# A change to a kernel

A Trainium2 kernel in raw Bass. Each change is traced through the code before it is run; then its result is given, and at the end why.

## The inputs

From the reference program:

~~~python
kernel_name = 'mk_adaln_ffn_d1_seqx_r8_1b29ed'
~~~

The reference program's inputs, by name, type and shape:

~~~text
x: float32 [128, 32, 128]
condB_tauraws: float32 [128]
cond_256: float32 [128, 32]
condB_bn2: float32 [128]
cond_1024: float32 [128, 128]
L0_cond_tau_ctx: float32 []
L0_cond_Wg: float32 [128, 256]
L0_cond_bg: float32 [128]
L0_cond_Wn1: float32 [32, 128]
L0_cond_bn1: float32 [32]
L0_cond_Wsoma: float32 [128, 128]
L0_cond_bsoma: float32 [128]
L0_cond_Wtemp: float32 [128, 128]
L0_cond_btemp: float32 [128]
L0_cond_Wout: float32 [128, 128]
L0_cond_gamma: float32 [128]
L0_cond_beta: float32 [128]
L0_ffn_w_router: float32 [128]
L0_ffn_W1: float32 [128, 512]
L0_ffn_b1: float32 [512]
L0_ffn_W2: float32 [512, 128]
L0_ffn_b2: float32 [128]
~~~

## The kernel

This version passes the check below. Parts that the changes do not touch are left out, as marked.

~~~python
from contextlib import ExitStack
import concourse.bass as bass
from concourse import mybir
P = 128
B, T, E, D, F, HN = 128, 32, 128, 128, 512, 32
# ... lines 6 to 19 stand in the diff
NF = F // P
BANK = 512
SLOT = 2 * BANK
NSLOT = 4
OW = E + 2
NP = 3
# ... lines 26 to 28 left out
F32 = mybir.dt.float32
F32R = mybir.dt.float32r
# ... lines 31 to 50 stand in the diff
    out, n = [], 0
    for i, step in enumerate(a):
        out.append(step)
        while n < len(b) and start + (end - start) * (n + 0.5) / len(b) <= (i + 1) / len(a):
# ... lines 55 to 68 stand in the diff
RING = [(s, i) for s in STEPS if s[0] in READERS for i in range(2 if s[0] == "state" else 1)]
USE = {u: n for n, u in enumerate(RING)}
def filled(step, i=0):
    return USE[step, i] // NSLOT + 1
def reads_before(step, i=0):
    n = USE[step, i]
# ... lines 75 to 80 stand in the diff
        def sb(name, shape, dt=F32):
            return ctx.enter_context(nc.sbuf_tensor(name, shape, dt))
# ... lines 83 to 85 left out
        ident = sb("ident", [P, P])
        ones = sb("ones", [P, P])
# ... lines 88 to 94 left out
        w1_sb = sb("w1_sb", [P, F])
        w2_sb = sb("w2_sb", [P, NF, E])
        turned_w = sb("turned_w", [P, 3 * P + HN])
        wgx_t, wgc_t, wsoma_t = (turned_w[:, i * P:(i + 1) * P] for i in range(3))
        wn1_t = turned_w[:, 3 * P:3 * P + HN]
        wn2_t = sb("wn2_t", [HN, D])
        wtemp_t = sb("wtemp_t", [P, E])
        wout_t = sb("wout_t", [P, OW])
        bg, bsoma, btemp = sb("bg", [P, 1]), sb("bsoma", [P, 1]), sb("btemp", [P, 1])
        bn1, bn2 = sb("bn1", [HN, 1]), sb("bn2", [P, 1])
        gamma_c, beta_c, router = sb("gamma_c", [P, 1]), sb("beta_c", [P, 1]), sb("router", [P, 1])
        b1_c = sb("b1_c", [P, NF])
        gamma_r, beta_r, b2_r = sb("gamma_r", [P, E]), sb("beta_r", [P, E]), sb("b2_r", [P, E])
# ... lines 108 to 113 stand in the diff
        blend_w = sb("blend_w", [P, E])
        decayed_hi, decayed_lo = sb("decayed_hi", [P, L, E], F32R), sb("decayed_lo", [P, L, E], F32R)
        powers = sb("powers", [P, L + 1])
        tail_row = sb("tail_row", [P, BT, T])
        tail = sb("tail", [P, D])
        rw = sb("rw", [P, 2])
# ... lines 120 to 130 stand in the diff
        state = sb("state", [P, BT, QT, E])
        carried = sb("carried", [P, 2, BR, L])
        prod = sb("prod", [P, NP, SLOT])
        prod_res = sb("prod_res", [P, NT, E])
        o_sb = sb("o_sb", [P, 2, NT, OW])
        stats = sb("stats", [P, NT, 6])
        small = sb("small", [P, 10, NT])
        score = sb("score", [P, T])
        score_b = sb("score_b", [P, T])
        compared = sb("compared", [P, 2, T, T], BF16)
        gt, eq = compared[:, 0], compared[:, 1]
# ... lines 142 to 148 stand in the diff
        down = sb("down", [P, NS, E])
        h1 = o_sb[0:HN].rearrange("p i n w -> p i (n w)")[:, :, 0:COLS]
        decayed = state[:, :, :, :].rearrange("p b n e -> p (b n) e")
        x_in = [sem(f"x_in{r}") for r in range(R)]
        wa_in, ba_in, tau_in, wb_in, rest_in = (sem(n) for n in ("wa_in", "ba_in", "tau_in", "wb_in", "rest_in"))
        own_pool, own_dve = sem("own_pool"), sem("own_dve")
# ... lines 155 to 161 left out
        gated_done, split_done = sem("gated_done"), sem("split_done")
        hi_done = sem("hi_done")
        acc_done = sem("acc_done")
        sg_done = sem("sg_done")
        var_done, std_done = sem("var_done"), sem("std_done")
        norm_done = sem("norm_done")
        score_done, sig_done = sem("score_done"), sem("sig_done")
# ... lines 169 to 195 stand in the diff
            return r * L + i
# ... lines 197 to 211 stand in the diff
                         allow_slow_non_contiguous=True).then_inc(rest_in, 16)
            sp.dma_start(gamma_r[:, :], row(gamma)).then_inc(rest_in, 16)
            sp.dma_start(beta_r[:, :], row(beta)).then_inc(rest_in, 16)
            sp.dma_start(b2_r[:, :], row(b_2)).then_inc(rest_in, 16)
# ... lines 216 to 222 stand in the diff
            nc.gpsimd.memset(ident[:, :], 0.0).then_inc(own_pool, 1)
            nc.gpsimd.memset(ones[:, :], 1.0).then_inc(own_pool, 1)
# ... lines 225 to 237 left out
            nc.gpsimd.affine_select(out=before[:, :, :], in_=before[:, :, :], compare_op=ALU.is_ge, fill=0.0,
                                    base=-1, pattern=[[1, T], [-1, T]], channel_multiplier=0).then_inc(consts, 1)
            pool.wait_ge(rest_in, REST)
            for step in STEPS:
# ... lines 242 to 279 stand in the diff
                             (btemp[:, :], col(b_temp)), (gamma_c[:, :], col(gamma)), (beta_c[:, :], col(beta)),
                             (router[:, :], col(w_router))):
                act.dma_start(dst, src).then_inc(wb_in, 16)
            for step in STEPS:
# ... lines 284 to 323 stand in the diff
                elif kind == "carry":
                    if r >= 2 and k == 0:
                        act.wait_ge(acc_done, sums_to(r - 1, 0))
# ... lines 327 to 336 stand in the diff
                        act.wait_ge(res_done, r - 1)
                        act.wait_ge(full(last), filled(last))
                    src = slot(step).rearrange("p (h n) -> p h n", h=2)[:, :, 0:2 * OW]
# ... lines 340 to 367 stand in the diff
            own = [0]
            def settled():
                own[0] += 1
                return own[0]
# ... lines 372 to 375 left out
            for step in STEPS:
                kind, r, k = step
                if kind in ("turn_a", "turn_b", "turn_c", "turn_d", "nat", "unit", "down", "scatter"):
                    dve.wait_ge(full(step), filled(step))
# ... lines 380 to 385 stand in the diff
                    nc.vector.reciprocal(alphas[:, :], tau_s[:, :]).then_inc(own_dve, 1)
                    dve.wait_ge(own_dve, settled())
                    nc.vector.tensor_copy(ctx_decay, alpha_ctx.to_broadcast([P, COLS])).then_inc(own_dve, 1)
                    dve.wait_ge(own_dve, settled())
# ... lines 390 to 398 left out
                elif kind == "alpha":
# ... lines 400 to 410 left out
                    nc.vector.tensor_scalar(sexp[:, :], sexp[:, :], srec[:, :], None, ALU.mult).then_inc(tabled, 1)
                    dve.wait_ge(wb_in, WB)
                    nc.vector.tensor_tensor(rw[:, 0:1], gamma_c[:, :], router[:, :], ALU.mult)
                    nc.vector.tensor_tensor(rw[:, 1:2], beta_c[:, :], router[:, :], ALU.mult).then_inc(tabled, 1)
# ... lines 415 to 427 stand in the diff
                                            ALU.subtract).then_inc(tabled, 1)
                elif kind == "turn_d":
                    nc.vector.tensor_copy(wout_t[:, E:E + 2], slot(step)[:, 0:2]).then_inc(read(step), 1)
                    nc.vector.tensor_copy(rsum[:, :], slot(step)[:, 2:4]).then_inc(read(step), 1)
# ... lines 432 to 442 stand in the diff
                    if r >= 2:
                        last = ("unit", r - 2, LAGS[-1])
# ... lines 445 to 465 stand in the diff
                        nc.vector.tensor_tensor(
                            state[:, 2 * i:2 * i + 2].rearrange("p b n e -> p (b n) e"),
                            slot(step, i).rearrange("p (n e) -> p n e", e=E),
                            blend_w[:, None, :].to_broadcast([P, 2 * QT, E]), ALU.mult).then_inc(read(step, i), 1)
                elif kind == "unit":
                    dve.wait_ge(gated_done, r + 1)
                    if k:
                        n = r * (L - 1) + LAGS.index(k) - 1
# ... lines 474 to 487 stand in the diff
                    for n in range(k * QT, (k + 1) * QT):
                        last = nc.vector.bn_stats(stats[:, n, :], o_sb[:, r % 2, n, 0:E])
# ... lines 490 to 497 stand in the diff
                    dve.wait_ge(own_dve, settled())
                    nc.vector.tensor_tensor(s[2], s[1], s[1], ALU.mult).then_inc(own_dve, 1)
                    dve.wait_ge(own_dve, settled())
                    nc.vector.scalar_tensor_tensor(out=s[4], in0=s[2], scalar=E / 4.0, in1=s[3],
                                                   op0=ALU.mult, op1=ALU.add).then_inc(own_dve, 1)
                    dve.wait_ge(own_dve, settled())
# ... lines 504 to 519 stand in the diff
                    nc.vector.transpose(score_b[:, :], score[:, :]).then_inc(own_dve, 1)
                    dve.wait_ge(own_dve, settled())
# ... lines 522 to 526 left out
                elif kind == "rank":
# ... lines 528 to 532 left out
                    dve.wait_ge(own_dve, settled())
                    nc.vector.tensor_reduce(rank_b[:, :], gt[:, :, :], AX_X, ALU.add).then_inc(own_dve, 1)
                    dve.wait_ge(own_dve, settled())
# ... lines 536 to 561 stand in the diff
            for step in STEPS:
                kind, r, k = step
                if kind not in READERS:
                    continue
                for i in range(2 if kind == "state" else 1):
# ... lines 567 to 573 stand in the diff
                    for i, w in enumerate((wg_in[:, 0:E], wg_in[:, E:2 * E], wsoma_in[:, :])):
                        nc.tensor.transpose(dst[:, i * P:(i + 1) * P], w, ident[:, :])
                    nc.tensor.transpose(dst[:, 3 * P:3 * P + HN], wn1_in[:, :], ident[0:HN, 0:HN])
                    last = nc.tensor.transpose(dst[0:HN, BANK:BANK + P], wn2_in[:, :], ident[:, :])
# ... lines 578 to 586 left out
                elif kind == "turn_d":
                    pe.wait_ge(tabled, 2)
                    nc.tensor.matmul(dst[:, 0:2], wout_in[:, :], rw[:, :], start=True, stop=True)
# ... lines 590 to 608 stand in the diff
                        last = nc.tensor.matmul(dst[:, half], wn2_t[:, :], h1[:, r % 2, half], start=True, stop=True)
# ... lines 610 to 622 stand in the diff
                            rows = slice(b * T, b * T + L)
                            to = slot(step, b // 2)[:, b % 2 * BANK + n * E:][:, 0:E]
                            last = nc.tensor.matmul(to, mod_nat[rows, q % 2, n, :], gated_nat[rows, q % 2, n, :],
# ... lines 626 to 629 left out
                elif kind == "carry":
                    for i in range(2):
                        pe.wait_ge(read(("state", r, k), i), reads_after(("state", r, k), i))
                    for n in range(QT):
                        for b in range(BT):
                            i = n * BT + b
                            last = nc.tensor.matmul(dst[:, i * L:(i + 1) * L], state[:, b, n, :],
                                                    powers[:, 1:L + 1], start=True, stop=True)
# ... lines 638 to 688 stand in the diff
                                                start=True, stop=True)
                last.then_inc(full(step), 1)
# ... lines 691 to 712 left out
~~~

## The check

Each version is built for the chip and then run in the instruction-level simulator with its race detector on. The run must end, and the outputs must be finite and agree with the reference within bounds. A version can fail by a data race, a semaphore race, a deadlock, NaN or inf, wrong values, a read of memory that it has not written, or a refusal by the build. The simulator fills memory that was never written with NaN and refuses most reads of bytes that still belong to an earlier tile.

## Change 1, to the kernel above

~~~diff
--- before.py
+++ after.py
@@ -6,14 +6,17 @@
 TOPK = T // 2
 L = T // 2
 NCH = T // L
-R = 4
-BR = B // R
-COLS = BR * T
 BT = P // T
-NT = COLS // P
 QT = 4
-NQ = NT // QT
 BQ = BT * QT
+QUADS = (1, 2, 2, 2, 1)
+BEFORE = tuple(sum(QUADS[:r]) for r in range(len(QUADS) + 1))
+R = len(QUADS)
+assert BEFORE[R] * BQ == B
+NQ = max(QUADS)
+NT = NQ * QT
+COLS = NT * P
+BR = NQ * BQ
 SEL = BT * TOPK
 NSEL = NT * SEL
 NS = NSEL // P
@@ -31,20 +34,29 @@
 BF16 = mybir.dt.bfloat16
 REST = 6 * 16
 WB = 7 * 16
-def stage_a(r0, r1):
-    both = (r0, r1)
-    return ([("xt", r, 0) for r in both] + [("context", r, 0) for r in both]
-            + [(kind, r, 0) for r in both for kind in ("soma", "h1")]
-            + [(kind, r, 0) for r in both for kind in ("wg", "mod")])
+def tiles(r):
+    return QUADS[r] * QT
+def per_quad(kind, r):
+    return [(kind, r, k) for k in range(QUADS[r])]
+def stage_a(r):
+    return [("xt", r, 0), ("context", r, 0), ("soma", r, 0), ("h1", r, 0), ("wg", r, 0), ("mod", r, 0)]
 def unit(r, *lags):
     return [("unit", r, lag) for lag in lags]
 def stage_b(r):
-    return ([("split", r, 0), ("nat", r, 0)] + unit(r, 0, 12, 1, 15) + [("state", r, 0)] + unit(r, 2, 13)
-            + [("nat", r, 1)] + unit(r, 3, 14) + [("carry", r, 0)] + unit(r, 4, 11) + [("state", r, 1)]
-            + unit(r, 5, 10, 6) + [("carry", r, 1)] + unit(r, 9, 7, 8) + [("sum", r, 0)])
+    last = QUADS[r] - 1
+    steps = [("split", r, 0), ("nat", r, 0)] + unit(r, 0, 12, 1, 15) + [("state", r, 0)] + unit(r, 2, 13)
+    if last:
+        steps += [("nat", r, 1)]
+    steps += unit(r, 3, 14) + [("carry", r, 0)] + unit(r, 4, 11)
+    if last:
+        steps += [("state", r, 1)]
+    steps += unit(r, 5, 10, 6)
+    if last:
+        steps += [("carry", r, 1)]
+    return steps + unit(r, 9, 7, 8) + [("sum", r, 0)]
 def stage_c1(r):
-    return [("gate", r, 0), ("out", r, 0), ("out", r, 1), ("var", r, 0), ("score", r, 0), ("rank", r, 0),
-            ("normed", r, 0), ("rank", r, 1), ("pick", r, 0)]
+    return ([("gate", r, 0)] + per_quad("out", r) + [("var", r, 0), ("score", r, 0), ("rank", r, 0),
+            ("normed", r, 0), ("rank", r, 1), ("pick", r, 0), ("residual", r, 0)])
 def stage_c2(r):
     return [("gather", r, 0), ("up", r, 0), ("up", r, 1), ("down", r, 0), ("scatter", r, 0)]
 def merged(a, b, start=0.0, end=1.0):
@@ -55,14 +67,16 @@
             out.append(b[n])
             n += 1
     return out + b[n:]
-FIRST = stage_a(0, 1)
-STEPS = ([("turn_a", 0, 0)] + FIRST[:2] + [("turn_b", 0, 0)] + FIRST[2:5] + [("alpha", 0, 0)] + FIRST[5:]
-         + [("turn_c", 0, 0), ("turn_d", 0, 0)]
-         + merged(stage_b(0), stage_a(2, 3))
-         + merged(stage_b(1), stage_c1(0), 0.2, 1.0)
-         + merged(merged(stage_b(2), stage_c2(0), 0.0, 0.5), stage_c1(1), 0.2, 1.0)
-         + merged(merged(stage_b(3), stage_c2(1), 0.0, 0.5), stage_c1(2), 0.2, 1.0)
-         + merged(stage_c2(2), stage_c1(3), 0.0, 1.0) + stage_c2(3))
+STEPS = ([("turn_a", 0, 0), ("xt", 0, 0), ("decay", 0, 0), ("context", 0, 0), ("soma", 0, 0), ("h1", 0, 0),
+          ("turn_b", 0, 0), ("xt", 1, 0), ("alpha", 0, 0), ("wg", 0, 0), ("turn_c", 0, 0), ("mod", 0, 0),
+          ("tables", 0, 0), ("context", 1, 0), ("turn_d", 0, 0)]
+         + merged(stage_b(0), stage_a(1)[2:] + stage_a(2))
+         + merged(stage_b(1), stage_a(3) + stage_a(4) + stage_c1(0), 0.0, 1.0)
+         + merged(stage_b(2), stage_c2(0) + stage_c1(1) + stage_c2(1), 0.0, 1.0)
+         + merged(stage_b(3), stage_c1(2) + stage_c2(2), 0.1, 1.0)
+         + merged(stage_b(4), stage_c1(3) + stage_c2(3), 0.1, 1.0)
+         + stage_c1(4) + stage_c2(4))
+QUAD = [(r, k) for r in range(R) for k in range(QUADS[r])]
 READERS = {"turn_a": 2, "turn_b": 2, "turn_c": 2, "turn_d": 2, "xt": 1, "soma": 1, "h1": 1, "wg": 1, "mod": 1,
            "nat": 2, "state": 1, "carry": 1, "unit": 1, "gate": 1, "out": 1, "gather": 2, "up": 2, "down": 1,
            "scatter": 1}
@@ -75,6 +89,9 @@
     return sum(READERS[s[0]] for s, _ in RING[n % NSLOT:n:NSLOT])
 def reads_after(step, i=0):
     return reads_before(step, i) + READERS[step[0]]
+H1_LAST = {r % 2: r for kind, r, k in STEPS if kind == "mod"}
+assert all(STEPS.index(("mod", r, 0)) < STEPS.index(("out", p, 0)) for p, r in H1_LAST.items())
+assert max(STEPS.index(("context", r, 0)) for r in range(R)) < STEPS.index(("rank", 0, 0))
 def adaln_ffn(nc, x, tau_raws, w_n2, b_n2, blend, tau_ctx, w_g, b_g, w_n1, b_n1, w_soma, b_soma,
               w_temp, b_temp, w_out, gamma, beta, w_router, w_1, b_1, w_2, b_2, out):
     with ExitStack() as ctx:
@@ -108,6 +125,7 @@
         taus = sb("taus", [P, 2])
         tau_e, tau_s, alphas = sb("tau_e", [P, 2]), sb("tau_s", [P, 2]), sb("alphas", [P, 2])
         alpha, alpha_ctx = alphas[:, 0:1], alphas[:, 1:2]
+        warm = sb("warm", [P, 1])
         smax, ssum, srec = sb("smax", [P, 1]), sb("ssum", [P, 1]), sb("srec", [P, 1])
         sexp = sb("sexp", [P, P])
         blend_t = sb("blend_t", [P, P])
@@ -120,11 +138,11 @@
         rsum = sb("rsum", [P, 2])
         rank_of = sb("rank_of", [P, SEL])
         before = sb("before", [P, T, T], BF16)
-        x_nat = sb("x_nat", [P, R, NT, E])
-        x_t = sb("x_t", [P, R, COLS])
-        ctx_acc = sb("ctx_acc", [P, R, COLS])
-        gm = sb("gm", [P, R, 2, COLS])
-        soma = sb("soma", [P, R, COLS])
+        x_nat = sb("x_nat", [P, B // BT, E])
+        x_t = sb("x_t", [P, B * T])
+        ctx_acc = sb("ctx_acc", [P, B * T])
+        gm = sb("gm", [P, 2 * B * T])
+        soma = sb("soma", [P, B * T])
         mod_hi, mod_lo = sb("mod_hi", [P, 2, COLS], F32R), sb("mod_lo", [P, 2, COLS], F32R)
         mod_nat = sb("mod_nat", [P, 2, QT, D])
         gated_nat = sb("gated_nat", [P, 2, QT, E])
@@ -142,7 +160,7 @@
         ctx_decay = compared[:, :, :, :].rearrange("p i t u -> p (i t u)").bitcast(F32)
         rank_b = sb("rank_b", [P, T])
         rank_n = sb("rank_n", [P, T])
-        weight = sb("weight", [P, NT])
+        weight = sb("weight", [P, 2, NT])
         pick = sb("pick", [P, NT, SEL])
         pick_t = sb("pick_t", [P, NS, P])
         hid_t = sb("hid_t", [P, NSEL])
@@ -169,27 +187,38 @@
         pick_done = sem("pick_done")
         res_done, xb_done = sem("res_done"), sem("xb_done")
         y_out = sem("y_out")
-        x_dram = x.rearrange("b t e -> (b t) e").rearrange("(r n p) e -> r p n e", p=P, n=NT)
-        y_dram = out.rearrange("b t e -> (b t) e").rearrange("(r n p) e -> r p n e", p=P, n=NT)
+        x_dram = x.rearrange("b t e -> (b t) e").rearrange("(n p) e -> p n e", p=P)
+        y_dram = out.rearrange("b t e -> (b t) e").rearrange("(n p) e -> p n e", p=P)
         def col(v):
             return v.rearrange("(p o) -> p o", o=1)
         def row(v):
             return v.rearrange("(o n) -> o n", o=1).to_broadcast([P, v.shape[0]])
         def slot(step, i=0):
             return ring[:, USE[step, i] % NSLOT, :]
+        def cols_of(step):
+            return slot(step)[:, 0:tiles(step[1]) * P]
         def full(step, i=0):
             return slot_full[USE[step, i] % NSLOT]
         def read(step, i=0):
             return slot_read[USE[step, i] % NSLOT]
-        gated = gm[:, :, 0, :]
-        sig = gm[:, :, 1, :]
-        inner = gm[:, :, :, :].rearrange("p r m n -> p r (m n)")
-        def lagged(buf, lag, shift=0):
+        def tiles_of(buf, r):
+            return buf[:, BEFORE[r] * QT:BEFORE[r + 1] * QT]
+        def part(buf, r, first=0, last=None):
+            last = tiles(r) * P if last is None else last
+            return buf[:, BEFORE[r] * BANK + first:BEFORE[r] * BANK + last]
+        def gated(r):
+            return gm[:, 2 * BEFORE[r] * BANK:][:, 0:QUADS[r] * BANK]
+        def sig(r):
+            return gm[:, (2 * BEFORE[r] + QUADS[r]) * BANK:][:, 0:QUADS[r] * BANK]
+        def inner(r, first, last):
+            return gm[:, 2 * BEFORE[r] * BANK + first:2 * BEFORE[r] * BANK + last]
+        def lagged(buf, r, lag, shift=0):
             t0 = shift * lag
-            return buf.rearrange("p (h b t) -> p h t b", h=2, t=L)[:, :, t0:t0 + L - lag, :]
-        def in_slot(buf, lag):
-            n = (L - lag) * NCH * BR // 2
-            return buf.rearrange("p (h n) -> p h n", h=2)[:, :, 0:n].rearrange("p h (t b) -> p h t b", t=L - lag)
+            return buf.rearrange("p (h b t) -> p h t b", h=QUADS[r], t=L)[:, :, t0:t0 + L - lag, :]
+        def in_slot(buf, r, lag):
+            n = (L - lag) * NCH * BQ
+            return buf[:, 0:QUADS[r] * BANK].rearrange("p (h n) -> p h n", h=QUADS[r])[:, :, 0:n].rearrange(
+                "p h (t b) -> p h t b", t=L - lag)
         LAGS = [k for kind, r, k in STEPS if kind == "unit" and r == 0]
         assert LAGS[0] == 0
         def sums_to(r, i):
@@ -197,15 +226,16 @@
         block = ctx.enter_context(nc.Block())
         @block.sync
         def _(sp):
-            sp.dma_start(x_nat[:, 0], x_dram[0]).then_inc(x_in[0], 16)
+            sp.dma_start(tiles_of(x_nat, 0), tiles_of(x_dram, 0)).then_inc(x_in[0], 16)
             sp.dma_start(wn1_in[:, :], w_n1).then_inc(wa_in, 16)
             sp.dma_start(wn2_in[:, :], w_n2).then_inc(wa_in, 16)
             sp.dma_start(taus[:, 1:2], tau_ctx.to_broadcast([P, 1])).then_inc(tau_in, 16)
-            sp.dma_start(x_nat[:, 1], x_dram[1]).then_inc(x_in[1], 16)
+            sp.dma_start(tiles_of(x_nat, 1), tiles_of(x_dram, 1)).then_inc(x_in[1], 16)
             sp.dma_start(bg[:, :], col(b_g)).then_inc(ba_in, 16)
             sp.dma_start(bn2[:, :], col(b_n2)).then_inc(ba_in, 16)
-            sp.dma_start(x_nat[:, 2], x_dram[2]).then_inc(x_in[2], 16)
-            sp.dma_start(x_nat[:, 3], x_dram[3]).then_inc(x_in[3], 16)
+            sp.dma_start(tiles_of(x_nat, 2), tiles_of(x_dram, 2)).then_inc(x_in[2], 16)
+            sp.dma_start(tiles_of(x_nat, 3), tiles_of(x_dram, 3)).then_inc(x_in[3], 16)
+            sp.dma_start(tiles_of(x_nat, 4), tiles_of(x_dram, 4)).then_inc(x_in[4], 16)
             sp.dma_start(w1_sb[:, :], w_1).then_inc(rest_in, 16)
             sp.dma_start(w2_sb[:, :, :], w_2.rearrange("(k p) e -> p k e", p=P)).then_inc(rest_in, 16)
             sp.dma_start(b1_c[:, :], b_1.rearrange("(k p) -> p k", p=P),
@@ -216,7 +246,7 @@
             for r in range(R):
                 step = ("scatter", r, 0)
                 sp.wait_ge(read(step), reads_after(step))
-                sp.dma_start(y_dram[r], x_nat[:, r]).then_inc(y_out, 16)
+                sp.dma_start(tiles_of(y_dram, r), tiles_of(x_nat, r)).then_inc(y_out, 16)
             sp.wait_ge(y_out, R * 16)
         @block.gpsimd
         def _(pool):
@@ -242,38 +272,39 @@
                 kind, r, k = step
                 if kind == "xt":
                     pool.wait_ge(read(step), reads_after(step))
-                    nc.gpsimd.tensor_tensor(x_nat[:, r], x_nat[:, r], beta_r[:, None, :].to_broadcast([P, NT, E]),
+                    x_r = tiles_of(x_nat, r)
+                    nc.gpsimd.tensor_tensor(x_r, x_r, beta_r[:, None, :].to_broadcast([P, tiles(r), E]),
                                             ALU.add).then_inc(xb_done, 1)
                 elif kind == "unit" and k > 0:
                     i = LAGS.index(k)
                     n = r * (L - 1) + i - 1
-                    dst = lagged(ctx_acc[:, r, :], k, shift=1)
+                    dst = lagged(part(ctx_acc, r), r, k, shift=1)
                     pool.wait_ge(read(step), reads_after(step))
                     if i > 1:
                         pool.wait_ge(acc_done, sums_to(r, i - 1))
-                    nc.gpsimd.tensor_tensor(dst, dst, in_slot(prod[:, n % NP, :], k), ALU.add).then_inc(acc_done, 1)
+                    nc.gpsimd.tensor_tensor(dst, dst, in_slot(prod[:, n % NP, :], r, k), ALU.add).then_inc(acc_done, 1)
                 elif kind == "sum":
-                    for q in range(NQ):
+                    for q in range(QUADS[r]):
                         pool.wait_ge(read(("carry", r, q)), reads_after(("carry", r, q)))
                     pool.wait_ge(acc_done, sums_to(r, L - 1))
-                    dst = ctx_acc[:, r, :].rearrange("p (b t) -> p b t", t=T)[:, :, L:]
-                    nc.gpsimd.tensor_tensor(dst, dst, carried[:, r % 2], ALU.add).then_inc(acc_done, 1)
-                elif kind == "pick":
-                    pool.wait_ge(norm_done, (r + 1) * NT)
+                    dst = part(ctx_acc, r).rearrange("p (b t) -> p b t", t=T)[:, :, L:]
+                    nc.gpsimd.tensor_tensor(dst, dst, carried[:, r % 2, 0:QUADS[r] * BQ], ALU.add).then_inc(acc_done, 1)
+                elif kind == "residual":
+                    pool.wait_ge(norm_done, BEFORE[r + 1] * QT)
                     if r:
                         pool.wait_ge(res_done, r)
-                    nc.gpsimd.tensor_tensor(prod_res[:, :, :], o_sb[:, r % 2, :, 0:E],
-                                            gamma_r[:, None, :].to_broadcast([P, NT, E]),
+                    nc.gpsimd.tensor_tensor(prod_res[:, 0:tiles(r), :], o_sb[:, r % 2, 0:tiles(r), 0:E],
+                                            gamma_r[:, None, :].to_broadcast([P, tiles(r), E]),
                                             ALU.mult).then_inc(own_pool, 1)
                     pool.wait_ge(own_pool, 6 + r)
                     pool.wait_ge(xb_done, r + 1)
-                    nc.gpsimd.tensor_tensor(x_nat[:, r], x_nat[:, r], prod_res[:, :, :],
+                    nc.gpsimd.tensor_tensor(tiles_of(x_nat, r), tiles_of(x_nat, r), prod_res[:, 0:tiles(r), :],
                                             ALU.add).then_inc(res_done, 1)
         @block.scalar
         def _(act):
             act.dma_start(wg_in[:, :], w_g).then_inc(wa_in, 16)
+            act.dma_start(taus[:, 0:1], col(tau_raws)).then_inc(tau_in, 16)
             act.dma_start(wsoma_in[:, :], w_soma).then_inc(wa_in, 16)
-            act.dma_start(taus[:, 0:1], col(tau_raws)).then_inc(tau_in, 16)
             act.dma_start(bsoma[:, :], col(b_soma)).then_inc(ba_in, 16)
             act.dma_start(bn1[:, :], col(b_n1)).then_inc(ba_in, 16)
             for dst, src in ((blend_in[:, :], blend), (wtemp_in[:, :], w_temp), (wout_in[:, :], w_out),
@@ -284,40 +315,42 @@
                 kind, r, k = step
                 if kind in ("xt", "soma", "h1", "wg", "mod", "nat", "carry", "gate", "out", "gather", "up"):
                     act.wait_ge(full(step), filled(step))
-                if kind == "turn_a":
+                if kind == "decay":
                     act.wait_ge(tau_in, 2 * 16)
                     nc.scalar.activation(tau_e[:, :], taus[:, :], ACT.Exp).then_inc(exped, 1)
+                    act.wait_ge(ba_in, 4 * 16)
                 elif kind == "turn_b":
                     act.wait_ge(alphas_done, 2)
                     nc.scalar.activation(sexp[:, :], blend_t[:, :], ACT.Exp, bias=smax[:, :],
                                          accum_out=ssum[:, :]).then_inc(exped, 1)
-                    act.wait_ge(ba_in, 4 * 16)
                 elif kind == "turn_d":
                     act.wait_ge(wb_in, WB)
                 elif kind == "xt":
-                    nc.scalar.activation(x_t[:, r, :], slot(step), ACT.Copy).then_inc(read(step), 1)
+                    nc.scalar.activation(part(x_t, r), cols_of(step), ACT.Copy).then_inc(read(step), 1)
                 elif kind == "soma":
-                    nc.scalar.activation(soma[:, r, :], slot(step), ACT.Gelu, bias=bsoma[:, :]).then_inc(read(step), 1)
+                    nc.scalar.activation(part(soma, r), cols_of(step), ACT.Gelu,
+                                         bias=bsoma[:, :]).then_inc(read(step), 1)
                 elif kind == "h1":
                     if r >= 2:
                         last = ("mod", r - 2, 0)
                         act.wait_ge(full(last), filled(last))
-                    nc.scalar.activation(h1[:, r % 2, :], slot(step)[0:HN, :], ACT.Gelu,
+                    nc.scalar.activation(h1[:, r % 2, 0:tiles(r) * P], cols_of(step)[0:HN], ACT.Gelu,
                                          bias=bn1[:, :]).then_inc(read(step), 1)
                 elif kind == "wg":
-                    nc.scalar.activation(gated[:, r, :], slot(step), ACT.Sigmoid, bias=bg[:, :]).then_inc(read(step), 1)
+                    nc.scalar.activation(gated(r), cols_of(step), ACT.Sigmoid, bias=bg[:, :]).then_inc(read(step), 1)
                 elif kind == "mod":
-                    nc.scalar.activation(sig[:, r, :], slot(step), ACT.Sigmoid, bias=bn2[:, :]).then_inc(read(step), 1)
+                    nc.scalar.activation(sig(r), cols_of(step), ACT.Sigmoid, bias=bn2[:, :]).then_inc(read(step), 1)
                 elif kind == "split":
                     act.wait_ge(read(("mod", r, 0)), reads_after(("mod", r, 0)))
                     if r >= 2:
                         last = ("unit", r - 2, LAGS[-1])
                         act.wait_ge(full(last), filled(last))
-                    nc.scalar.activation(mod_hi[:, r % 2, :], sig[:, r, :], ACT.Copy, bias=0.5).then_inc(hi_done, 1)
+                    nc.scalar.activation(mod_hi[:, r % 2, 0:tiles(r) * P], sig(r), ACT.Copy,
+                                         bias=0.5).then_inc(hi_done, 1)
                 elif kind == "nat":
-                    q = r * NQ + k
+                    q = BEFORE[r] + k
                     if q >= 2:
-                        last = ("state", (q - 2) // NQ, (q - 2) % NQ)
+                        last = ("state", *QUAD[q - 2])
                         act.wait_ge(full(last, 1), filled(last, 1))
                     nc.scalar.activation(gated_nat[:, q % 2, :, :].rearrange("p n e -> p (n e)"),
                                          slot(step)[:, BANK:], ACT.Copy).then_inc(read(step), 1)
@@ -327,10 +360,11 @@
                     dst = carried[:, r % 2, k * BQ:(k + 1) * BQ, :].rearrange("p b t -> p (b t)")
                     nc.scalar.activation(dst, slot(step)[:, 0:BQ * L], ACT.Copy).then_inc(read(step), 1)
                 elif kind == "gate":
-                    nc.scalar.activation(x_t[:, r, :], slot(step), ACT.Sigmoid, bias=btemp[:, :]).then_inc(read(step), 1)
+                    nc.scalar.activation(part(x_t, r), cols_of(step), ACT.Sigmoid,
+                                         bias=btemp[:, :]).then_inc(read(step), 1)
                 elif kind == "out":
                     if r < 2 and k == 0:
-                        last = ("mod", r + 2, 0)
+                        last = ("mod", H1_LAST[r], 0)
                         act.wait_ge(full(last), filled(last))
                     elif k == 0:
                         last = ("gather", r - 2, 0)
@@ -340,28 +374,31 @@
                     dst = o_sb[:, r % 2, k * QT:(k + 1) * QT, :].rearrange("p (h n) w -> p h (n w)", h=2)
                     nc.scalar.activation(dst, src, ACT.Copy).then_inc(read(step), 1)
                 elif kind == "var":
+                    nc.scalar.activation(warm[:, :], ones[:, 0:1], ACT.Sqrt)
                     act.wait_ge(var_done, r + 1)
-                    nc.scalar.activation(small[:, 6, :], small[:, 5, :], ACT.Sqrt).then_inc(std_done, 1)
-                elif kind == "score":
+                    nc.scalar.activation(small[:, 6, 0:tiles(r)], small[:, 5, 0:tiles(r)], ACT.Sqrt).then_inc(std_done, 1)
+                elif kind == "normed":
                     act.wait_ge(score_done, r + 1)
-                    nc.scalar.activation(small[:, 9, :], score[:, 0:NT], ACT.Sigmoid).then_inc(sig_done, 1)
-                elif kind == "normed":
-                    for n in range(NT):
+                    for n in range(tiles(r)):
                         nc.scalar.activation(o_sb[:, r % 2, n, 0:E], o_sb[:, r % 2, n, 0:E], ACT.Identity,
                                              bias=small[:, 8, n:n + 1],
                                              scale=small[:, 7, n:n + 1]).then_inc(norm_done, 1)
+                    nc.scalar.activation(small[:, 9, 0:tiles(r)], score[:, 0:tiles(r)], ACT.Tanh,
+                                         scale=0.5).then_inc(sig_done, 1)
                 elif kind == "gather":
-                    nc.scalar.activation(hid_t[:, :], slot(step)[:, 0:BANK], ACT.Identity, bias=beta_c[:, :],
+                    nc.scalar.activation(hid_t[:, 0:tiles(r) * SEL], slot(step)[:, 0:tiles(r) * SEL], ACT.Identity, bias=beta_c[:, :],
                                          scale=gamma_c[:, :]).then_inc(read(step), 1)
-                    nc.scalar.activation(pick_t[:, :, :].rearrange("p n k -> p (n k)"), slot(step)[:, BANK:],
+                    nc.scalar.activation(pick_t[:, 0:tiles(r) // 2, :].rearrange("p n k -> p (n k)"),
+                                         slot(step)[:, BANK:BANK + tiles(r) // 2 * P],
                                          ACT.Copy).then_inc(read(step), 1)
                 elif kind == "up":
                     if r == 0 and k == 0:
                         act.wait_ge(rest_in, REST)
+                    n_sel = tiles(r) * SEL
                     for i in range(2):
                         f = 2 * k + i
-                        nc.scalar.activation(inner[:, r, f * NSEL:(f + 1) * NSEL],
-                                             slot(step)[:, i * BANK:(i + 1) * BANK], ACT.Gelu_apprx_tanh,
+                        nc.scalar.activation(inner(r, f * n_sel, (f + 1) * n_sel),
+                                             slot(step)[:, i * BANK:i * BANK + n_sel], ACT.Gelu_apprx_tanh,
                                              bias=b1_c[:, f:f + 1]).then_inc(read(step), 1)
         @block.vector
         def _(dve):
@@ -380,6 +417,7 @@
                 if kind == "turn_a":
                     nc.vector.tensor_copy(turned_w[:, :], slot(step)[:, 0:3 * P + HN]).then_inc(read(step), 1)
                     nc.vector.tensor_copy(wn2_t[:, :], slot(step)[0:HN, BANK:BANK + P]).then_inc(read(step), 1)
+                elif kind == "decay":
                     dve.wait_ge(exped, 1)
                     nc.vector.tensor_scalar(tau_s[:, :], tau_e[:, :], 1.0, None, ALU.add).then_inc(own_dve, 1)
                     dve.wait_ge(own_dve, settled())
@@ -415,13 +453,13 @@
                 elif kind == "turn_c":
                     nc.vector.tensor_copy(blend_w[:, :], slot(step)[:, 0:P]).then_inc(read(step), 1)
                     nc.vector.tensor_copy(tail[:, :], slot(step)[:, P:2 * P]).then_inc(read(step), 1)
-                    dve.wait_ge(read(step), reads_after(step))
-                    nc.vector.tensor_copy(decayed[:, 0, :], blend_w[:, :]).then_inc(own_dve, 1)
-                    dve.wait_ge(own_dve, settled())
-                    for lag in range(1, L):
-                        nc.vector.tensor_scalar(decayed[:, lag, :], decayed[:, lag - 1, :], alpha, None,
-                                                ALU.mult).then_inc(own_dve, 1)
-                        dve.wait_ge(own_dve, settled())
+                elif kind == "tables":
+                    turned = ("turn_c", 0, 0)
+                    dve.wait_ge(read(turned), reads_after(turned))
+                    nc.vector.tensor_tensor(decayed, blend_w[:, None, :].to_broadcast([P, L, E]),
+                                            powers[:, 0:L, None].to_broadcast([P, L, E]),
+                                            ALU.mult).then_inc(own_dve, 1)
+                    dve.wait_ge(own_dve, settled())
                     nc.vector.tensor_copy(decayed_hi[:, :, :], decayed).then_inc(own_dve, 1)
                     dve.wait_ge(own_dve, settled())
                     nc.vector.tensor_tensor(decayed_lo[:, :, :], decayed, decayed_hi[:, :, :].bitcast(F32),
@@ -432,11 +470,11 @@
                 elif kind == "context":
                     dve.wait_ge(alphas_done, 1)
                     dve.wait_ge(read(("xt", r, 0)), reads_after(("xt", r, 0)))
-                    nc.vector.tensor_tensor_scan(ctx_acc[:, r, :], ctx_decay, x_t[:, r, :], 0.0, ALU.mult,
+                    nc.vector.tensor_tensor_scan(part(ctx_acc, r), ctx_decay[:, 0:tiles(r) * P], part(x_t, r), 0.0, ALU.mult,
                                                  ALU.add).then_inc(ctx_done, 1)
                 elif kind == "wg":
                     dve.wait_ge(read(step), reads_after(step))
-                    nc.vector.tensor_tensor(gated[:, r, :], gated[:, r, :], x_t[:, r, :],
+                    nc.vector.tensor_tensor(gated(r), gated(r), part(x_t, r),
                                             ALU.mult).then_inc(gated_done, 1)
                 elif kind == "split":
                     dve.wait_ge(read(("mod", r, 0)), reads_after(("mod", r, 0)))
@@ -445,21 +483,21 @@
                         dve.wait_ge(full(last), filled(last))
                     dve.wait_ge(hi_done, r + 1)
                     nc.vector.scalar_tensor_tensor(
-                        out=mod_lo[:, r % 2, :], in0=sig[:, r, :], scalar=0.5, in1=mod_hi[:, r % 2, :].bitcast(F32),
-                        op0=ALU.add, op1=ALU.subtract).then_inc(split_done, 1)
+                        out=mod_lo[:, r % 2, 0:tiles(r) * P], in0=sig(r), scalar=0.5,
+                        in1=mod_hi[:, r % 2, 0:tiles(r) * P].bitcast(F32), op0=ALU.add, op1=ALU.subtract).then_inc(split_done, 1)
                 elif kind == "nat":
-                    q = r * NQ + k
+                    q = BEFORE[r] + k
                     if q >= 2:
-                        last = ("state", (q - 2) // NQ, (q - 2) % NQ)
+                        last = ("state", *QUAD[q - 2])
                         dve.wait_ge(full(last, 1), filled(last, 1))
                     nc.vector.scalar_tensor_tensor(
                         out=mod_nat[:, q % 2], in0=slot(step)[:, 0:BANK].rearrange("p (n d) -> p n d", n=QT),
                         scalar=0.5, in1=tail[:, None, :].to_broadcast([P, QT, D]), op0=ALU.add,
                         op1=ALU.mult).then_inc(read(step), 1)
                 elif kind == "state":
-                    q = r * NQ + k
+                    q = BEFORE[r] + k
                     if q:
-                        last = ("carry", (q - 1) // NQ, (q - 1) % NQ)
+                        last = ("carry", *QUAD[q - 1])
                         dve.wait_ge(full(last), filled(last))
                     for i in range(2):
                         dve.wait_ge(full(step, i), filled(step, i))
@@ -474,14 +512,14 @@
                         if n >= NP:
                             m = n - NP
                             dve.wait_ge(acc_done, sums_to(m // (L - 1), m % (L - 1) + 1))
-                        dst = in_slot(prod[:, n % NP, :], k)
+                        dst = in_slot(prod[:, n % NP, :], r, k)
                     else:
-                        dst = lagged(ctx_acc[:, r, :], 0)
-                    nc.vector.tensor_tensor(dst, in_slot(slot(step), k), lagged(gated[:, r, :], k),
+                        dst = lagged(part(ctx_acc, r), r, 0)
+                    nc.vector.tensor_tensor(dst, in_slot(slot(step), r, k), lagged(gated(r), r, k),
                                             ALU.mult).then_inc(read(step), 1)
                 elif kind == "gate":
                     dve.wait_ge(read(step), reads_after(step))
-                    nc.vector.tensor_tensor(x_t[:, r, :], x_t[:, r, :], soma[:, r, :],
+                    nc.vector.tensor_tensor(part(x_t, r), part(x_t, r), part(soma, r),
                                             ALU.mult).then_inc(sg_done, 1)
                 elif kind == "out":
                     dve.wait_ge(read(step), reads_after(step))
@@ -490,8 +528,8 @@
                     last.then_inc(own_dve, 1)
                     dve.wait_ge(own_dve, settled())
                 elif kind == "var":
-                    m_e, v_e, m_o, v_o = (stats[:, :, i] for i in (1, 2, 4, 5))
-                    s = [small[:, i, :] for i in range(10)]
+                    s = [small[:, i, 0:tiles(r)] for i in range(10)]
+                    m_e, v_e, m_o, v_o = (stats[:, 0:tiles(r), i] for i in (1, 2, 4, 5))
                     nc.vector.tensor_tensor(s[0], m_e, m_o, ALU.add)
                     nc.vector.tensor_tensor(s[3], v_e, v_o, ALU.add)
                     nc.vector.tensor_tensor(s[1], m_e, m_o, ALU.subtract).then_inc(own_dve, 1)
@@ -504,16 +542,17 @@
                     nc.vector.tensor_scalar(s[5], s[4], 1.0 / E, 1e-5, ALU.mult, ALU.add).then_inc(var_done, 1)
                 elif kind == "score":
                     dve.wait_ge(std_done, r + 1)
+                    s = [small[:, i, 0:tiles(r)] for i in range(10)]
                     nc.vector.reciprocal(s[7], s[6]).then_inc(own_dve, 1)
                     dve.wait_ge(own_dve, settled())
                     nc.vector.scalar_tensor_tensor(out=s[8], in0=s[0], scalar=-0.5, in1=s[7],
                                                    op0=ALU.mult, op1=ALU.mult)
-                    nc.vector.tensor_tensor(s[3], o_sb[:, r % 2, :, E], s[7], ALU.mult).then_inc(own_dve, 1)
+                    nc.vector.tensor_tensor(s[3], o_sb[:, r % 2, 0:tiles(r), E], s[7], ALU.mult).then_inc(own_dve, 1)
                     dve.wait_ge(own_dve, settled())
                     nc.vector.scalar_tensor_tensor(out=s[4], in0=s[8], scalar=rsum[:, 0:1], in1=s[3],
                                                    op0=ALU.mult, op1=ALU.add).then_inc(own_dve, 1)
                     dve.wait_ge(own_dve, settled())
-                    nc.vector.tensor_scalar(score[:, 0:NT], s[4], rsum[:, 1:2], None,
+                    nc.vector.tensor_scalar(score[:, 0:tiles(r)], s[4], rsum[:, 1:2], None,
                                             ALU.add).then_inc(score_done, 1)
                 elif kind == "rank" and k == 0:
                     dve.wait_ge(score_done, r + 1)
@@ -536,26 +575,35 @@
                     nc.vector.transpose(rank_n[:, :], rank_b[:, :]).then_inc(own_dve, 1)
                     dve.wait_ge(own_dve, settled())
                 elif kind == "pick":
-                    nc.vector.tensor_tensor(pick[:, :, :], rank_of[:, None, :].to_broadcast([P, NT, SEL]),
-                                            rank_n[:, 0:NT, None].to_broadcast([P, NT, SEL]),
+                    n = tiles(r)
+                    if r:
+                        last = ("gather", r - 1, 0)
+                        dve.wait_ge(full(last), filled(last))
+                    nc.vector.tensor_tensor(pick[:, 0:n, :], rank_of[:, None, :].to_broadcast([P, n, SEL]),
+                                            rank_n[:, 0:n, None].to_broadcast([P, n, SEL]),
                                             ALU.is_equal).then_inc(pick_done, 1)
                     dve.wait_ge(sig_done, r + 1)
-                    nc.vector.scalar_tensor_tensor(out=weight[:, :], in0=rank_n[:, 0:NT], scalar=float(TOPK),
-                                                   in1=small[:, 9, :], op0=ALU.is_lt,
+                    nc.vector.tensor_scalar(weight[:, r % 2, 0:n], small[:, 9, 0:n], 0.5, 0.5, ALU.mult,
+                                            ALU.add).then_inc(own_dve, 1)
+                    dve.wait_ge(own_dve, settled())
+                    nc.vector.scalar_tensor_tensor(out=weight[:, r % 2, 0:n], in0=rank_n[:, 0:n], scalar=float(TOPK),
+                                                   in1=weight[:, r % 2, 0:n], op0=ALU.is_lt,
                                                    op1=ALU.mult).then_inc(own_dve, 1)
                     dve.wait_ge(own_dve, settled())
                 elif kind == "down":
                     dve.wait_ge(rest_in, REST)
                     nc.vector.tensor_tensor(
-                        down[:, :, :], slot(step)[:, 0:BANK].rearrange("p (n e) -> p n e", e=E),
-                        b2_r[:, None, :].to_broadcast([P, NS, E]), ALU.add).then_inc(read(step), 1)
+                        down[:, 0:tiles(r) // 2, :],
+                        slot(step)[:, 0:tiles(r) // 2 * E].rearrange("p (n e) -> p n e", e=E),
+                        b2_r[:, None, :].to_broadcast([P, tiles(r) // 2, E]), ALU.add).then_inc(read(step), 1)
                 elif kind == "scatter":
                     dve.wait_ge(res_done, r + 1)
-                    for n in range(NT):
+                    for n in range(tiles(r)):
+                        res = x_nat[:, BEFORE[r] * QT + n, :]
                         src = slot(step)[:, n % 2 * BANK + n // 2 * E:][:, 0:E]
                         last = nc.vector.scalar_tensor_tensor(
-                            out=x_nat[:, r, n, :], in0=src, scalar=weight[:, n:n + 1], in1=x_nat[:, r, n, :],
-                            op0=ALU.mult, op1=ALU.add)
+                            out=res, in0=src, scalar=weight[:, r % 2, n:n + 1], in1=res, op0=ALU.mult,
+                            op1=ALU.add)
                     last.then_inc(read(step), 1)
         @block.tensor
         def _(pe):
@@ -567,7 +615,7 @@
                     if reads_before(step, i):
                         pe.wait_ge(read(step, i), reads_before(step, i))
                 dst = slot(step)
-                banks = [slice(i * BANK, (i + 1) * BANK) for i in range(2)]
+                banks = [slice(i * BANK, (i + 1) * BANK) for i in range(QUADS[r])]
                 if kind == "turn_a":
                     pe.wait_ge(wa_in, 4 * 16)
                     pe.wait_ge(consts, 1)
@@ -590,19 +638,20 @@
                     last = nc.tensor.matmul(dst[:, 2:4], ones[:, :], rw[:, :], start=True, stop=True)
                 elif kind == "xt":
                     pe.wait_ge(x_in[r], 16)
-                    for n in range(NT):
-                        last = nc.tensor.transpose(dst[:, n * P:(n + 1) * P], x_nat[:, r, n, :], ident[:, :])
+                    for n in range(tiles(r)):
+                        last = nc.tensor.transpose(dst[:, n * P:(n + 1) * P], x_nat[:, BEFORE[r] * QT + n, :],
+                                                   ident[:, :])
                 elif kind in ("soma", "h1"):
                     pe.wait_ge(read(("turn_a", 0, 0)), reads_after(("turn_a", 0, 0)))
                     pe.wait_ge(read(("xt", r, 0)), reads_after(("xt", r, 0)))
                     w, rows = (wsoma_t, P) if kind == "soma" else (wn1_t, HN)
                     for half in banks:
-                        last = nc.tensor.matmul(dst[0:rows, half], w, x_t[:, r, half], start=True, stop=True)
+                        last = nc.tensor.matmul(dst[0:rows, half], w, part(x_t, r, half.start, half.stop), start=True, stop=True)
                 elif kind == "wg":
                     pe.wait_ge(ctx_done, r + 1)
                     for half in banks:
-                        nc.tensor.matmul(dst[:, half], wgx_t, x_t[:, r, half], start=True, stop=False)
-                        last = nc.tensor.matmul(dst[:, half], wgc_t, ctx_acc[:, r, half], start=False, stop=True)
+                        nc.tensor.matmul(dst[:, half], wgx_t, part(x_t, r, half.start, half.stop), start=True, stop=False)
+                        last = nc.tensor.matmul(dst[:, half], wgc_t, part(ctx_acc, r, half.start, half.stop), start=False, stop=True)
                 elif kind == "mod":
                     pe.wait_ge(read(("h1", r, 0)), reads_after(("h1", r, 0)))
                     for half in banks:
@@ -610,13 +659,13 @@
                 elif kind == "nat":
                     pe.wait_ge(gated_done, r + 1)
                     pe.wait_ge(read(("mod", r, 0)), reads_after(("mod", r, 0)))
-                    for i, src in enumerate((sig, gated)):
+                    for i, src in enumerate((sig(r), gated(r))):
                         for n in range(QT):
-                            tile = src[:, r, (k * QT + n) * P:(k * QT + n + 1) * P]
+                            tile = src[:, (k * QT + n) * P:(k * QT + n + 1) * P]
                             last = nc.tensor.transpose(dst[:, i * BANK + n * P:i * BANK + (n + 1) * P], tile,
                                                        ident[:, :])
                 elif kind == "state":
-                    q = r * NQ + k
+                    q = BEFORE[r] + k
                     pe.wait_ge(read(("nat", r, k)), reads_after(("nat", r, k)))
                     for n in range(QT):
                         for b in range(BT):
@@ -638,51 +687,54 @@
                 elif kind == "unit":
                     pe.wait_ge(split_done, r + 1)
                     pe.wait_ge(tabled, 3)
-                    to = in_slot(dst, k)
+                    to = in_slot(dst, r, k)
                     parts = ((decayed_lo, mod_hi), (decayed_hi, mod_lo), (decayed_hi, mod_hi))
                     for i, (w, m) in enumerate(parts):
-                        src = lagged(m[:, r % 2, :], k)
-                        for h in range(2):
+                        src = lagged(m[:, r % 2, 0:tiles(r) * P], r, k)
+                        for h in range(QUADS[r]):
                             last = nc.tensor.matmul(to[:, h], w[:, k, :], src[:, h], start=(i == 0),
                                                     stop=(i == len(parts) - 1))
                 elif kind == "gate":
                     pe.wait_ge(acc_done, (r + 1) * L)
                     for half in banks:
-                        last = nc.tensor.matmul(dst[:, half], wtemp_t[:, :], ctx_acc[:, r, half],
+                        last = nc.tensor.matmul(dst[:, half], wtemp_t[:, :], part(ctx_acc, r, half.start, half.stop),
                                                 start=True, stop=True)
                 elif kind == "out":
                     pe.wait_ge(sg_done, r + 1)
                     for n in range(QT):
                         at = n // 2 * BANK + n % 2 * OW
-                        tile = x_t[:, r, (k * QT + n) * P:(k * QT + n + 1) * P]
+                        tile = part(x_t, r, (k * QT + n) * P, (k * QT + n + 1) * P)
                         last = nc.tensor.matmul(dst[:, at:at + OW], tile, wout_t[:, :], start=True, stop=True)
                 elif kind == "gather":
                     pe.wait_ge(pick_done, r + 1)
-                    pe.wait_ge(norm_done, (r + 1) * NT)
-                    for n in range(NS):
+                    pe.wait_ge(norm_done, BEFORE[r + 1] * QT)
+                    for n in range(tiles(r) // 2):
                         nc.tensor.transpose(dst[:, BANK + n * P:BANK + (n + 1) * P],
                                             pick[:, 2 * n:2 * n + 2, :].rearrange("p n k -> p (n k)"), ident[:, :])
-                    for n in range(NT):
+                    for n in range(tiles(r)):
                         last = nc.tensor.matmul(dst[:, n * SEL:(n + 1) * SEL], o_sb[:, r % 2, n, 0:E], pick[:, n, :],
                                                 start=True, stop=True)
                 elif kind == "up":
                     pe.wait_ge(read(("gather", r, 0)), reads_after(("gather", r, 0)))
                     pe.wait_ge(rest_in, REST)
-                    for i, half in enumerate(banks):
+                    n_sel = tiles(r) * SEL
+                    for i in range(2):
                         f = 2 * k + i
-                        last = nc.tensor.matmul(dst[:, half], w1_sb[:, f * P:(f + 1) * P], hid_t[:, :],
+                        last = nc.tensor.matmul(dst[:, i * BANK:i * BANK + n_sel], w1_sb[:, f * P:(f + 1) * P],
+                                                hid_t[:, 0:n_sel],
                                                 start=True, stop=True)
                 elif kind == "down":
                     for i in range(2):
                         pe.wait_ge(read(("up", r, i)), reads_after(("up", r, i)))
-                    for n in range(NS):
+                    for n in range(tiles(r) // 2):
                         for f in range(NF):
-                            src = inner[:, r, f * NSEL + n * P:f * NSEL + (n + 1) * P]
+                            at = f * tiles(r) * SEL + n * P
+                            src = inner(r, at, at + P)
                             last = nc.tensor.matmul(dst[:, n * E:(n + 1) * E], src, w2_sb[:, f, :],
                                                     start=(f == 0), stop=(f == NF - 1))
                 elif kind == "scatter":
                     pe.wait_ge(read(("down", r, 0)), reads_after(("down", r, 0)))
-                    for n in range(NT):
+                    for n in range(tiles(r)):
                         rows = slice(n % 2 * SEL, (n % 2 + 1) * SEL)
                         last = nc.tensor.matmul(dst[:, n % 2 * BANK + n // 2 * E:][:, 0:E],
                                                 pick_t[rows, n // 2, :], down[rows, n // 2, :],
~~~

### Trace

1. The hunks, in order:
- Constants: four equal rounds become `QUADS = (1, 2, 2, 2, 1)`, so `BEFORE = (0,1,3,5,7,8)`, R = 5, NT = 8, COLS = 1024, BR = 32.
- Step lists: new `decay`, `tables` and `residual`, and a new merge order.
- `H1_LAST` and two asserts.
- Buffers: `warm`, flat `x_nat`, `x_t`, `ctx_acc`, `gm`, `soma`, and a two-deep `weight`.
- Helpers `cols_of`, `part`, `gated`, `sig`, `inner`, `lagged`, `in_slot`.
- SP: five x loads and five stores.
- Pool: per-round sizes; the residual moves to its own step.
- ACT: `decay` split from `turn_a`, the `ba_in` wait moved, `warm` Sqrt, Tanh in `normed` instead of Sigmoid in `score`.
- DVE: `tables` from `powers`, a `pick` wait, weight as half tanh plus half.
- PE: `banks` per round, per-round loops.

2. Geometry. BT = 4, T = 32, BQ = 16, so `BEFORE[R] * BQ` = 8*16 = 128 = B. x_nat has 128/4 = 32 tiles; round 4 takes tiles 28:32. `gm` has 8192 columns: round 0 has gated 0:512 and sig 512:1024; round 1 has gated 1024:2048 and sig 2048:3072; round 4 starts at 7168, with sig 7680:8192. `inner` needs 4*tiles*64 = 256*tiles columns, and the round owns 1024*QUADS = 256*tiles. It fits exactly. Space grows by `warm` (4 bytes) and `weight` (32 bytes), before any padding.

3. Lagged views. With QUADS = 1, `part` has 512 columns, seen as h=1, b=32, t=16. `in_slot` takes n = (16-lag)*2*16 columns: 512 at lag 0, 32 at lag 15. For QUADS = 2 this repeats at stride 512, one bank per h, so each matmul stays in one PSUM bank. The producing `to[:, h]` and the reading `in_slot(slot(step), r, k)` use the same columns.

4. Does any wait point forward in STEPS? PE, ACT, DVE and Pool walk the same list, so a cycle needs a forward wait. Prefix: `turn_a`, xt0, `decay`: ACT increments `exped` to 1 and DVE waits for 1 in that step. context0 follows with `alphas_done`, whose printed first consumer is `context`; the producing line is left out. `turn_b` precedes `alpha`, `turn_c` precedes `tables`, and `tables` precedes every unit, so `tabled` runs 1, 2 (alpha), 3 (tables).
`split(r)` needs mod(r): mod1 and mod2 are merged with stage_b(0), mod3 and mod4 with stage_b(1), each before its own stage_b. xt1 and context1 are in the prefix and `stage_a(1)[2:]` drops exactly those two.

5. Quad indices. QUAD is (0,0),(1,0),(1,1),(2,0),(2,1),(3,0),(3,1),(4,0). nat(1,1) is q = 2 and waits for state(0,0), earlier. nat(4,0) is q = 7 and waits for state(3,0), earlier. state(1,1) waits for carry(1,0), which stage_b puts before it. state(2,0) waits for carry(1,1), in the previous stage. One-quad rounds have no second nat, state or carry, and `sum` loops `range(QUADS[r])`. All close.

6. Accumulator counts. Each round gives 15 lag sums plus one `sum`, 16 = L, whatever its width. gate(0) waits for 16, gate(4) for 80. The prod reuse at n = 15 waits for m = 12, `sums_to(0, 13)`, three products back. ACT carry(2,0) waits for `sums_to(1,0)` = 16, past sum(0), the last reader of `carried[:, 0]`.

7. h1 shares o_sb. H1_LAST is {0: 4, 1: 3}. mod4 precedes out0 since `stage_a(3) + stage_a(4) + stage_c1(0)` is sequential, and out0 waits for full(mod4). h1(4) writes half 0 after full(mod2). out(2) waits for gather(0) and residual(0); gather(0) is in the stage_b(2) segment, out(2) in the next. Width 1024 fits in 8*130 = 1040. No overlap is left unordered.

8. Does ctx_decay get overwritten by the ranking too early? It aliases `compared`; the largest context is r = 4, in stage_a(4), before rank(0), as the assert states. Both are on DVE, and rank(0) first waits for `score_done`, raised by a DVE instruction after the last context.

9. `tables`. `decayed` is the state buffer viewed as 16 by 128. blend_w is ordered by the wait on turn_c's reads, and no state write comes earlier. `powers[:, 0:L]` reads column 0; the writer is in lines left out. The tensor has L+1 columns and carry reads 1:L+1, which fits column 0 holding power zero, but the printed lines do not show it. Both inputs are SBUF tensors starting at partition 0, so the differing-quadrant case of the Trainium skill's Vector page does not arise.
The removed chained multiply and its waits go together; the product differs only in rounding.

10. `warm`. It reads `ones`, a Pool memset. ACT has by then waited for gate(r), a PE step after turn_d, which itself reads `ones`; the PE's wait for the constants therefore covers ACT if it covers the old PE read. `warm` has no reader. Its rewrites are separated by `std_done`, then `score_done` back to ACT, and the Trainium skill states that the ACT queue is strict FIFO.

11. `normed`. ACT waits for score_done >= r+1. s[8] precedes s[3], whose `own_dve` is waited, then s[4], then score; so s[7] and s[8] are complete. ACT normalises and then writes small[9] by Tanh with scale 0.5; 0.5*tanh(x/2)+0.5 equals the sigmoid. pick(r) on DVE waits `sig_done` r+1, so score(r+1) cannot overwrite score, s[7] or s[8] while ACT reads. small[9] is rewritten only after score_done r+2, after pick(r)'s waited read. The in-place weight multiply waits for `settled()`.

12. Stale columns: round 0 writes score columns 0:4, but the transpose reads `score[:, :]`, all 32. Previously columns 0:8 were written before this read. What fills the rest is in lines left out; columns 8:32 had to be filled already. If that fill covered only 8:32, columns 4:8 would be unwritten in round 0. If it covers the whole tensor, the extra columns only make extra rows after the transpose, whose ranks land in rank_n columns 4:8 and are not read by `0:n`. Round 4 leaves finite values of round 3. The printed lines do not decide it; this is the main risk, with step 9's column 0.

13. `pick`, `gather`, FFN. pick(r) waits full(gather r-1), which is earlier for all r: c2(0) precedes c1(1), and gather(3) precedes c1(4). For 4 tiles, gather writes 256 columns in bank 0 and 2*128 in bank 1, and ACT reads just those. `up` writes i*512 to i*512+256; ACT reads the same. `down` reads 256 columns; scatter uses two tiles per bank. hid_t, pick_t and down are reused only after later PE steps, and the Trainium skill states that matmuls complete in program order.

14. Pool residual. Five initial own_pool increments are implied by the old 6+r; residual(r) makes it 6+r, as waited. norm_done reaches BEFORE[r+1]*4: 4, 12, 20, 28, 32, matching tiles. prod_res reuse waits res_done r, and scatter waits res_done r+1. Loads of x_in[4] and the fifth store match `R * 16`.

15. `banks` has one entry for r = 0. Printed turn steps use explicit slices; lines 578 to 586 are left out. ba_in is now waited in `decay`, before soma0, the first bias user; its four DMAs are bg, bn2, bsoma and bn1.

16. No fault follows from the printed lines. The riskiest new access, ACT's score and small reads in `normed`, is closed by `act.wait_ge(score_done, r + 1)` and by pick's `dve.wait_ge(sig_done, r + 1)`. What remains is the unseen fill of score and of powers column 0; were either missing, an unwritten read would come first. The forecast is a pass.

Verdict before the run: it passes the check (chance of passing: 82 in 100).

### Result

The version passed the check.

## Why change 1 passed

A near version failed with a data race:

~~~text
RaceCondition: Single-core race (core 0)
WRITE(pick) without proper synchronization with prior op READ(pick) which is PE instruction #540, but this WRITE is only synchronized with PE instructions through #539.
Prior Instruction I-2236 :  PE Matmult wait:S[norm_done]>=4 out=[dt.float32@ring_set+2560:[[4096, 128], [1, 128]]] in=[dt.float32@ident_set:[[128, 128], [1, 128]], dt.float32@pick_set:[[512, 128], [1, 128]]] start_tensor_calc=True stop_tensor_calc=True is_transpose=True tile_size=(128, 128) tile_position=(0, 0) 
[cut]
~~~

From that version to this one (the hunks that bear on the fault; 2 others are left out):

~~~diff
--- before.py
+++ after.py
@@ -72,9 +72,9 @@
           ("tables", 0, 0), ("context", 1, 0), ("turn_d", 0, 0)]
          + merged(stage_b(0), stage_a(1)[2:] + stage_a(2))
-         + merged(stage_b(1), stage_a(3) + stage_a(4), 0.0, 0.6)
-         + merged(stage_b(2), stage_c1(0) + stage_c1(1), 0.0, 1.0)
-         + merged(stage_b(3), stage_c2(0) + stage_c2(1) + stage_c1(2), 0.0, 1.0)
-         + merged(stage_b(4), stage_c2(2) + stage_c1(3), 0.0, 1.0)
-         + merged(stage_c2(3), stage_c1(4), 0.0, 1.0) + stage_c2(4))
+         + merged(stage_b(1), stage_a(3) + stage_a(4) + stage_c1(0), 0.0, 1.0)
+         + merged(stage_b(2), stage_c2(0) + stage_c1(1) + stage_c2(1), 0.0, 1.0)
+         + merged(stage_b(3), stage_c1(2) + stage_c2(2), 0.1, 1.0)
+         + merged(stage_b(4), stage_c1(3) + stage_c2(3), 0.1, 1.0)
+         + stage_c1(4) + stage_c2(4))
 QUAD = [(r, k) for r in range(R) for k in range(QUADS[r])]
 READERS = {"turn_a": 2, "turn_b": 2, "turn_c": 2, "turn_d": 2, "xt": 1, "soma": 1, "h1": 1, "wg": 1, "mod": 1,
@@ -577,13 +577,16 @@
                 elif kind == "pick":
                     n = tiles(r)
+                    if r:
+                        last = ("gather", r - 1, 0)
+                        dve.wait_ge(full(last), filled(last))
                     nc.vector.tensor_tensor(pick[:, 0:n, :], rank_of[:, None, :].to_broadcast([P, n, SEL]),
                                             rank_n[:, 0:n, None].to_broadcast([P, n, SEL]),
                                             ALU.is_equal).then_inc(pick_done, 1)
                     dve.wait_ge(sig_done, r + 1)
-                    nc.vector.tensor_scalar(weight[:, 0:n], small[:, 9, 0:n], 0.5, 0.5, ALU.mult,
+                    nc.vector.tensor_scalar(weight[:, r % 2, 0:n], small[:, 9, 0:n], 0.5, 0.5, ALU.mult,
                                             ALU.add).then_inc(own_dve, 1)
                     dve.wait_ge(own_dve, settled())
-                    nc.vector.scalar_tensor_tensor(out=weight[:, 0:n], in0=rank_n[:, 0:n], scalar=float(TOPK),
-                                                   in1=weight[:, 0:n], op0=ALU.is_lt,
+                    nc.vector.scalar_tensor_tensor(out=weight[:, r % 2, 0:n], in0=rank_n[:, 0:n], scalar=float(TOPK),
+                                                   in1=weight[:, r % 2, 0:n], op0=ALU.is_lt,
                                                    op1=ALU.mult).then_inc(own_dve, 1)
                     dve.wait_ge(own_dve, settled())
~~~

The easiest place to break was the reuse of `pick`, a single buffer that DVE rewrites each round while PE reads it in `gather`. In this version `pick(r)` first executes `last = ("gather", r - 1, 0)` and `dve.wait_ge(full(last), filled(last))`. The increment of `full` sits on the last matmul of the gather, after both its transposes and its matmuls have read `pick`; the Trainium skill states that matmuls complete in program order, so the wait covers every read.

The near version lacks that wait. Its step list put `stage_c1(0) + stage_c1(1)` ahead of `stage_c2(0)`, so pick(1) came before gather(0) in every engine's walk. The message names a write of `pick` against PE transpose I-2236, waiting `norm_done` >= 4, which is round 0's count: the gather of round 0, with DVE ordered only through PE #539, one instruction short.

The wait alone would point forward in that order. The new order puts `stage_c2(0)` before `stage_c1(1)`, and likewise for later rounds, so the wait is met by earlier work. In that order DVE has also already waited, in scatter(r-1), for a PE step that follows gather(r-1), so the order by itself covers these reads and the wait states it directly. `weight`, read by scatter(r), is also doubled by `r % 2`. In the near version's order pick(1) would have rewritten a single `weight` before scatter(0) read it; in the new order scatter(r) comes before pick(r+1) on DVE, with DVE's `own_dve` waits of round r+1 between them, so the doubling is not what that order needs. The rule comes from the message and the code.

On a chip. No chip run of this version is shown, and a pass in the simulator leaves that open.

The trace in hindsight. The forecast was right. Step 13 decided it: it named the wait on `full(gather r-1)` and checked that the gather comes earlier, though it did not say that the wait protects the read of `pick`. It left the reuse of `weight` across rounds unexamined: `r % 2` gives two buffers, and scatter(r) precedes even pick(r+1) in the order. It also did not see that scatter(r-1), earlier on DVE, already covers the wait in `pick(r)`.
Step 14 rests on a count in left-out lines, "Five initial own_pool increments", taken from `6 + r`; the pass agrees with it.
Steps 9 and 12 left open column 0 of `powers` and the fill of `score`; step 10 rested on the PE's wait for the constants, whose increment is in left-out lines. The pass settles these in the simulator.

To carry over. When rounds are reordered so that a producer of the next round may run before the consumer of the last, check each single-buffered tile for a wait on the last reader, and check that this reader comes earlier in the shared step order.
